# A change to a kernel

A Trainium2 kernel in raw Bass. Each change is traced through the code before it is run; then its result is given, and at the end why.

## The inputs

From the reference program:

~~~python
kernel_name = 'mk_decoder_preln_d1_seqx_r4_10c95d'
~~~

The reference program's inputs, by name, type and shape:

~~~text
x: float32 [16, 128, 512]
ctx_2048: float32 [16, 128, 512]
L0_attn_wq: float32 [2048, 512]
L0_attn_wk: float32 [2048, 512]
L0_attn_wv: float32 [2048, 512]
L0_attn_wo: float32 [512, 2048]
L0_attn_q_norm_w: float32 [128]
L0_attn_k_norm_w: float32 [128]
L0_attn_rope_cos: float32 [512, 64]
L0_attn_rope_sin: float32 [512, 64]
L0_xattn_w: float32 [512]
L0_xattn_u: float32 [512]
L0_ffn_gate_w: float32 [16, 512]
L0_ffn_w1: float32 [16, 704, 512]
L0_ffn_w2: float32 [16, 512, 352]
L0_ffn_shared_w1: float32 [1408, 512]
L0_ffn_shared_w2: float32 [512, 704]
~~~

## The kernel

This version passes the check below. Parts that the changes do not touch are left out, as marked.

~~~python
from contextlib import ExitStack
import concourse.bass as bass
from concourse import mybir
F32 = mybir.dt.float32
F32R = mybir.dt.float32r
ACT = mybir.ActivationFunctionType
ALU = mybir.AluOpType
AX = mybir.AxisListType
P = 128
B, T, D = 16, 128, 512
NH, DH = 16, 128
E, TOPK, I = 16, 6, 352
NE = E + 2
KC = D // P
HG = 2
NG = NH // HG
IP = 384
IC = IP // P
NQ = B // 2
WCOLS = KC * 2 * I + IC * D
PIECE = WCOLS // B
QK_COLS, V_COLS = KC * 512, KC * 256
W2_AT = KC * 2 * I
NSTEP_B, NSTEP_F = NG * B, NE * B
LN_EPS, RMS_EPS = 1e-5, 1e-6
SCALE, CAP = DH ** -0.5, 50.0
NEG = -1e38
TERMS = ((0, 0), (0, 1), (1, 0))
def wait(eng, sem, count):
    if not isinstance(count, int) or count > 0:
        eng.wait_ge(sem, count)
def build(nc, x, ctxT, weights, qw, kw, cos2, sin2, wkv_w, wkv_u, gateT, out):
    xT_att = nc.dram_tensor("xT_att", (B, P, 2 * D), F32, kind="Internal").ap()
    xT_ffn = nc.dram_tensor("xT_ffn", (B, P, 2 * D), F32, kind="Internal").ap()
    with ExitStack() as ctx:
        def sb(name, shape, dt=F32):
            return ctx.enter_context(nc.sbuf_tensor(name, shape, dt))
        def sem(name):
            return ctx.enter_context(nc.semaphore(name))
        xres = sb("xres", [P, B, D])
# ... lines 41 to 43 left out
        ident = sb("ident", [P, P])
        comb = sb("comb", [P, NE, B])
        expo = sb("expo", [P, 4])
        st6 = sb("st6", [P, 2, 2, 6])
        mv = sb("mv", [P, 2, 2, 2])
        rstd = sb("rstd", [P, 2, 2])
        xn = sb("xn", [P, 2, 2, D])
        stage = sb("stage", [P, 2, 2, D], F32R)
        qkT = sb("qkT", [P, 2, 512], F32R)
        vE = sb("vE", [P, 2, 2, HG, 130], F32R)
        pT = sb("pT", [P, 2, HG, T], F32R)
        oT = sb("oT", [P, 2, HG, T], F32R)
        hT = sb("hT", [P, 2, IP], F32R)
        rope = sb("rope", [P, NH * DH])
# ... lines 58 to 64 left out
        def seg(name):
            return sb(name, [P, KC * 2, T + 1])
        kS, oS, a2, e2, e2v, pS, qS, wrst = (seg(n) for n in ("kS", "oS", "a2", "e2", "e2v", "pS", "qS", "wrst"))
        dE, aA, vS = (sb(n, [P, KC * 2, T]) for n in ("dE", "aA", "vS"))
        wcol = sb("wcol", [P, KC])
# ... lines 70 to 74 left out
        mx, sm, rsm, cnt = (sb(n, [P, B]) for n in ("mx", "sm", "rsm", "cnt"))
        def flat(t):
            return t[:, :, :].rearrange("p a b -> p (a b)")
        sq, rot = flat(a2)[:, 0:512], flat(e2)[:, 0:512]
        th, ex, on = flat(e2v)[:, 0:256], flat(pS)[:, 0:256], flat(qS)[:, 0:256]
        tg, a1, hid = flat(kS)[:, 0:I], flat(oS)[:, 0:I], flat(a2)[:, 0:IP]
        sin_in = [flat(kS)[:, 0:NH * DH // 2], flat(oS)[:, 0:NH * DH // 2]]
        qw_in, kw_in = flat(dE)[:, 0:DH], flat(aA)[:, 0:DH]
        bank = [ctx.enter_context(nc.psum_tensor(f"bank{i}", [P, 512], F32)) for i in range(8)]
        piece_in = [sem("piece_in0"), sem("piece_in1")]
        piece_hi, piece_lo = sem("piece_hi"), sem("piece_lo")
        stats_done, aggr_done, rstd_done, ln_done = sem("stats_done"), sem("aggr_done"), sem("rstd_done"), sem("ln_done")
        var_done = sem("var_done")
        ident_done = sem("ident_done")
        sites = []
        def wait_apart(dve, sem_, count):
            wait(dve, sem_, count)
            if not isinstance(count, int):
                sites.append(sem_)
                dve.tensor_copy(hold[:, len(sites):len(sites) + 1], hold[:, 0:1])
        def ln_stats(dve, k, b, slot):
            for j in range(2):
                dve.bn_stats(st6[:, slot, j, :], xres[:, b + j, :]).then_inc(stats_done, 1)
            for j in range(2):
                wait_apart(dve, stats_done, 2 * k + j + 1)
                dve.bn_aggr(mv[:, slot, j, :], st6[:, slot, j, :]).then_inc(aggr_done, 1)
            dve.wait_ge(aggr_done, 2 * k + 2)
            dve.tensor_scalar(rstd[:, slot, :], mv[:, slot, :, 1], LN_EPS, None, ALU.add).then_inc(var_done, 1)
        def ln_pool(pool, k, slot):
            pool.wait_ge(var_done, k + 1)
            pool.tensor_tensor(rstd[:, slot, :], rstd[:, slot, :], expo[:, 0:2], ALU.pow).then_inc(rstd_done, 1)
        def ln_norm(dve, k, b, slot):
            dve.wait_ge(rstd_done, k + 1)
            for j in range(2):
                dve.tensor_scalar(xn[:, slot, j, :], xres[:, b + j, :], mv[:, slot, j, 0:1],
                                  rstd[:, slot, j:j + 1], ALU.subtract, ALU.mult).then_inc(ln_done, 1)
        def transposes(pe, out, src, done):
            for c in range(KC):
                last = pe.transpose(out[:, c * P:(c + 1) * P], src(c), ident[:, :])
            last.then_inc(done, 1)
        def piece_act(act, even, par, gpar, at):
            act.wait_ge(piece_in[par], 8 * even + 16)
            act.activation(w_hl[0][:, gpar, at], raw[:, par, :], ACT.Copy).then_inc(piece_hi, 1)
        def piece_pool(pool, number, par, gpar, at):
            pool.wait_ge(piece_hi, number + 1)
            pool.tensor_tensor(w_hl[1][:, gpar, at], raw[:, par, :], w_hl[0][:, gpar, at].bitcast(F32),
                               ALU.subtract).then_inc(piece_lo, 1)
        def looped(eng, body, n):
            body(0)
            with eng.Fori(1, n) as q:
                body(q)
        ld_x0, ld_x1, ld_x, ld_c, ld_t, consts = sem("ld_x0"), sem("ld_x1"), sem("ld_x"), sem("ld_c"), sem("ld_t"), sem("consts")
        trA, hiA, loA, stA, tabs = sem("trA"), sem("hiA"), sem("loA"), sem("stA"), sem("tabs")
        def normed_pairs(eng, step):
            step(-1, True, False)
            step(0, True, True)
            with eng.Fori(1, NQ - 1) as q:
                step(q, True, True)
            step(NQ - 1, False, True)
        with nc.Block() as block:
            @block.sync
            def _(sp):
                xt = x.rearrange("b t d -> t b d")
                for at, done in ((slice(0, 2), ld_x0), (slice(2, 4), ld_x1), (slice(4, B), ld_x)):
                    sp.dma_start(xres[:, at, :], xt[:, at, :]).then_inc(done, 16)
                for par in range(2):
                    sp.dma_start(raw[:, par, :], weights[par]).then_inc(piece_in[par], 16)
                half = NH * DH // 2
                for dst, src in ((rope[:, :], cos2), (sin_in[0], sin2[0:half]), (sin_in[1], sin2[half:]),
                                 (qw_in, qw), (kw_in, kw)):
                    sp.dma_start(dst, src.partition_broadcast(P)).then_inc(ld_t, 16)
                for dst, src in ((wcol[:, :], wkv_w), (ucol[:, :], wkv_u), (flat(gate), gateT)):
                    sp.dma_start(dst, src).then_inc(ld_c, 16)
                def store(q):
                    for j in range(2):
                        sp.wait_ge(hiA, 2 * q + j + 1)
                        sp.wait_ge(loA, 2 * q + j + 1)
                        sp.dma_start(xT_att[2 * q + j],
                                     stage[:, j, :, :].rearrange("p h n -> p (h n)").bitcast(F32)).then_inc(stA, 16)
                with sp.Fori(0, NQ - 1) as q:
                    store(q)
                    for par in range(2):
                        sp.wait_ge(piece_lo, 2 * q + par + 1)
                        sp.dma_start(raw[:, par, :], weights[2 * q + 2 + par]).then_inc(piece_in[par], 16)
                store(NQ - 1)
                sp.wait_ge(stA, 16 * B)
            @block.scalar
            def _(act):
                def body(q):
                    for j in range(2):
                        act.wait_ge(trA, 2 * q + j + 1)
                        if j == 0:
                            wait(act, stA, 32 * q)
                        act.activation(stage[:, j, 0, :], bank[j][:, :], ACT.Copy).then_inc(hiA, 1)
                    for par in range(2):
                        piece_act(act, 2 * q, par, 0, bass.ds((2 * q + par) * PIECE, PIECE))
                looped(act, body, NQ)
            @block.gpsimd
            def _(pool):
                pool.memset(expo[:, :], -0.5).then_inc(consts, 1)
                pool.memset(ident[:, :], 0.0).then_inc(consts, 1)
                pool.wait_ge(consts, 2)
                pool.affine_select(out=ident[:, :], in_=ident[:, :], compare_op=ALU.not_equal, fill=1.0, base=0,
                                   pattern=[[-1, P]], channel_multiplier=1).then_inc(ident_done, 1)
                pool.memset(mask[:, :, :], 1.0).then_inc(consts, 1)
                pool.memset(kscale[:, :], SCALE / CAP).then_inc(consts, 1)
                pool.memset(hold[:, :], 0.0).then_inc(consts, 1)
                pool.wait_ge(consts, 5)
                pool.affine_select(out=mask[:, :, :], in_=mask[:, :, :], compare_op=ALU.is_ge, fill=0.0, base=0,
                                   pattern=[[0, HG], [1, T]], channel_multiplier=-1).then_inc(consts, 1)
                pool.memset(comb[:, E:NE, :], 0.5).then_inc(consts, 1)
                for par in range(2):
                    pool.memset(vE[:, par, 0, :, 128:129].bitcast(F32), 1.0).then_inc(consts, 1)
                    pool.memset(vE[:, par, 0, :, 129:130].bitcast(F32), 0.0).then_inc(consts, 1)
                    pool.memset(vE[:, par, 1, :, 128:130].bitcast(F32), 0.0).then_inc(consts, 1)
                def step(q, front, mid):
                    if front:
                        ln_pool(pool, q + 1, 0)
                    if mid:
                        for par in range(2):
                            piece_pool(pool, 2 * q + par, par, 0, bass.ds((2 * q + par) * PIECE, PIECE))
                normed_pairs(pool, step)
            @block.vector
            def _(dve):
                dve.wait_ge(consts, 5)
                def step(q, front, mid):
                    if front:
                        if isinstance(q, int):
                            dve.wait_ge((ld_x0, ld_x1)[q + 1], 16)
                        else:
                            dve.wait_ge(ld_x, 16)
                        ln_stats(dve, q + 1, 2 * q + 2, 0)
                    if mid:
                        for j in range(2):
                            dve.wait_ge(hiA, 2 * q + j + 1)
                            dve.tensor_tensor(stage[:, j, 1, :], bank[j][:, :], stage[:, j, 0, :].bitcast(F32),
                                              ALU.subtract).then_inc(loA, 1)
                    if front:
                        ln_norm(dve, q + 1, 2 * q + 2, 0)
                normed_pairs(dve, step)
            @block.tensor
            def _(pe):
                pe.wait_ge(ident_done, 1)
                def step(q, front, mid):
                    if front:
                        for j in range(2):
                            pe.wait_ge(ln_done, 2 * q + j + 3)
                            if mid:
                                pe.wait_ge(hiA, 2 * q + j + 1)
                                pe.wait_ge(loA, 2 * q + j + 1)
                            transposes(pe, bank[j], lambda c: xn[:, 0, j, c * P:(c + 1) * P], trA)
                normed_pairs(pe, step)
# ... lines 227 to 234 left out
        S_, OT_, V_, Y_, O_, QT_ = bank[2:8]
# ... lines 236 to 252 left out
        with nc.Block() as block:
            @block.sync
            def _(sp):
                def step(s, par, b, first, fw, bw, front, mid, back, tail):
                    if not front:
                        return
                    wait(sp, v_done, s - 1)
                    sp.dma_start(xT[:, par, :, :].rearrange("p h n -> p (h n)").bitcast(F32),
                                 xT_att[b]).then_inc(xT_in[par], 16)
                    wait(sp, piece_lo, B + s - 1)
                    sp.dma_start(raw[:, par, :], weights[s + B]).then_inc(piece_in[par], 16)
                attention(sp, step)
# ... lines 265 to 364 left out
            def _(dve):
                def step(s, par, b, first, fw, bw, front, mid, back, tail):
# ... lines 367 to 378 left out
                    if tail:
                        dve.wait_ge(wo_done, s - 2)
                        bb = b - 3 if not isinstance(b, int) else (b - 3) % B
                        dve.tensor_tensor(xres[:, bb, :], xres[:, bb, :], Y_[:, :], ALU.add).then_inc(acc_done, 1)
                    if back:
                        dve.wait_ge(pv_done, s - 1)
                        av = O_[:, 0:HG * 130].rearrange("p (h n) -> p h n", h=HG)
                        dve.reciprocal(rden[:, :], av[:, :, DH]).then_inc(rden_done, 1)
                        dve.wait_ge(rden_done, s - 1)
                        dve.tensor_tensor(heads(on), av[:, :, 0:DH],
                                          rden[:, :].unsqueeze(2).to_broadcast([P, HG, DH]),
                                          ALU.mult).then_inc(on_done, 1)
                    if front:
                        dve.wait_ge(pw_done, s + 1)
                        dve.wait_ge(k_out, s + 1)
                        for h in range(HG):
                            at = first * (HG * DH // B) + h * DH
                            dve.scalar_tensor_tensor(out=rot[:, h * DH:(h + 1) * DH],
                                                     in0=bank[par][:, h * DH:(h + 1) * DH], scalar=rr[:, h:h + 1],
                                                     in1=rope[:, bass.ds(at, DH)], op0=ALU.mult,
                                                     op1=ALU.mult).then_inc(rot_done, 1)
                        dve.wait_ge(v_hi, s + 1)
                        dve.tensor_tensor(vE[:, par, 1, :, 0:DH], heads(V_[:, 0:256]),
                                          vE[:, par, 0, :, 0:DH].bitcast(F32), ALU.subtract).then_inc(v_lo, 1)
                    if back:
                        dve.wait_ge(oT_hi, s - 1)
                        dve.tensor_tensor(oT[:, 1, :, :], heads(OT_[:, 0:256]), oT[:, 0, :, :].bitcast(F32),
                                          ALU.subtract).then_inc(oT_lo, 1)
                    if mid:
                        dve.wait_ge(p_hi, s)
                        dve.tensor_tensor(pT[:, 1, :, :], heads(ex), pT[:, 0, :, :].bitcast(F32),
                                          ALU.subtract).then_inc(p_lo, 1)
                half = NH * DH // 2
                dve.wait_ge(ld_t, 80)
                dve.tensor_tensor(rope[:, :], rope[:, :], rope[:, :], ALU.mult).then_inc(tabs, 1)
                for i in range(2):
                    dve.tensor_tensor(sin_in[i], sin_in[i], sin_in[i], ALU.mult).then_inc(tabs, 1)
                dve.tensor_tensor(qw_in, qw_in, kw_in, ALU.mult).then_inc(tabs, 1)
                dve.wait_ge(tabs, 4)
                for i in range(2):
                    part = rope[:, i * half:(i + 1) * half]
                    dve.tensor_tensor(part, part, sin_in[i], ALU.add).then_inc(tabs, 1)
                dve.wait_ge(tabs, 6)
                all_heads = rope[:, :].rearrange("p (h d) -> p h d", h=NH)
                dve.tensor_tensor(all_heads, all_heads, qw_in.unsqueeze(1).to_broadcast([P, NH, DH]),
                                  ALU.mult).then_inc(tabs, 1)
                attention(dve, step)
            @block.gpsimd
            def _(pool):
                def step(s, par, b, first, fw, bw, front, mid, back, tail):
                    if front:
                        pool.wait_ge(ms_done, s + 1)
                        pool.tensor_tensor(rr[:, :], rr[:, :], expo[:, :], ALU.pow).then_inc(pw_done, 1)
                        wait(pool, th_done, 2 * s - 2)
                        pool.wait_ge(pw_done, s + 1)
                        pool.tensor_tensor(rk[:, par, :], rr[:, HG:4], kscale[:, :], ALU.mult).then_inc(rms_done, 1)
                        piece_pool(pool, s + B, par, 1 - fw, bass.ds(b * PIECE, PIECE))
                    if mid:
                        pool.wait_ge(ex_done, s)
                        pool.tensor_tensor(heads(ex), heads(ex), mask[:, :, :], ALU.mult).then_inc(mask_done, 1)
                attention(pool, step)
        (consW, trK, kT_in, o_scan, d2_done, e2a_done, d_done, emin, amin, a2_done, e2_done, aA_done, dE_done,
# ... lines 441 to 448 left out
        LN_W, LN_LAST = NQ, 2 * NQ - 1
        def mixed_pairs(eng, step):
            step(-1, True, False, False)
            step(0, True, True, False)
            with eng.Fori(1, NQ - 1) as q:
                step(q, True, True, True)
            step(NQ - 1, False, True, True)
            step(NQ, False, False, True)
        def call_front(q):
            return LN_W + (max(2 * q + 1, 0) if isinstance(q, int) else 2 * q + 1)
        def call_back(q):
            return LN_W + (min(2 * q, LN_LAST) if isinstance(q, int) else 2 * q)
        with nc.Block() as block:
            @block.sync
            def _(sp):
                def step(q, front, mid, back):
                    if front:
                        wait(sp, trY, 2 * q + 2)
                        sp.dma_start(vS[:, :, :].rearrange("p a t -> p (a t)"), ctxT[q + 1]).then_inc(v_in, 16)
                    if back:
                        for j in range(2):
                            sp.wait_ge(hiW, 2 * q + j - 1)
                            sp.wait_ge(loW, 2 * q + j - 1)
                            sp.dma_start(xT_ffn[2 * q + j - 2],
                                         stage[:, j, :, :].rearrange("p h n -> p (h n)").bitcast(F32))\
                                .then_inc(stW, 16)
                mixed_pairs(sp, step)
                sp.wait_ge(stW, 16 * B)
            @block.tensor
            def _(pe):
                def step(q, front, mid, back):
                    if back:
                        for j in range(2):
                            pe.wait_ge(ln_done, 2 * call_back(q) + j + 1)
                            transposes(pe, bank[4 + j], lambda c: xn[:, 1, j, c * P:(c + 1) * P], trX)
                    if front:
                        for j in range(2):
                            pe.wait_ge(ln_done, 2 * call_front(q) + j + 1)
                            wait(pe, kT_in, 2 * q + 2)
                            transposes(pe, bank[j], lambda c: xn[:, 0, j, c * P:(c + 1) * P], trK)
                    if mid:
                        pe.wait_ge(y_done, q + 1)
                        for j in range(2):
                            transposes(pe, bank[2 + j], lambda c: vS[:, 2 * c + j, :], trY)
                    if back:
                        if isinstance(q, int) and q == 1:
                            pe.wait_ge(gate_w, 2)
                        for j in range(2):
                            pe.wait_ge(hiW, 2 * q + j - 1)
                            pe.wait_ge(loW, 2 * q + j - 1)
                            n = 0
                            for c in range(KC):
                                for a, w in TERMS:
                                    last = pe.matmul(bank[6][:, j * E:(j + 1) * E],
                                                     stage[:, j, a, c * P:(c + 1) * P], gate_hl[:, w, c, :],
                                                     start=n == 0, stop=n == 11)
                                    n += 1
                            last.then_inc(lg_done, 1)
                pe.wait_ge(gate_w, 2)
                mixed_pairs(pe, step)
            @block.scalar
            def _(act):
                act.activation(gate_hl[:, 0, :, :], gate[:, :, :], ACT.Copy).then_inc(gate_w, 1)
                def step(q, front, mid, back):
                    if mid:
                        act.wait_ge(d2_done, 4 * q + 4)
                        act.activation(a2[:, :, 1:T + 1], a2[:, :, 1:T + 1], ACT.Exp).then_inc(a2_done, 1)
                        act.wait_ge(e2a_done, q + 1)
                        act.activation(e2[:, :, 1:T + 1], e2[:, :, 1:T + 1], ACT.Exp).then_inc(e2_done, 1)
                        act.wait_ge(amin, q + 1)
                        act.activation(aA[:, :, :], aA[:, :, :], ACT.Exp).then_inc(aA_done, 1)
                        act.wait_ge(emin, q + 1)
                        act.activation(dE[:, :, :], dE[:, :, :], ACT.Exp).then_inc(dE_done, 1)
                    if back:
                        for j in range(2):
                            act.wait_ge(trX, 2 * q + j - 1)
                            if isinstance(q, int) and q == 1:
                                pass
                            elif j == 0:
                                act.wait_ge(stW, 32 * q - 32)
                                act.wait_ge(lg_done, 2 * q - 2)
                            act.activation(stage[:, j, 0, :], bank[4 + j][:, :], ACT.Copy).then_inc(hiW, 1)
                    if front:
                        for j in range(2):
                            act.wait_ge(trK, 2 * q + j + 3)
                            act.activation(cj(kS, j)[:, :, 1:T + 1],
                                           bank[j][:, :].rearrange("p (c t) -> p c t", c=KC),
                                           ACT.Copy).then_inc(kT_in, 1)
                    if back:
                        act.wait_ge(lg_done, 2 * q)
                        act.activation(lg[:, :, :].rearrange("p b e -> p (b e)")[:, bass.ds((2 * q - 2) * E, 2 * E)],
                                       bank[6][:, 0:2 * E], ACT.Copy).then_inc(lg_in, 1)
                act.wait_ge(consW, 1)
                mixed_pairs(act, step)
            @block.gpsimd
            def _(pool):
                def step(q, front, mid, back):
                    if mid:
                        pool.wait_ge(o_scan, q + 1)
                        pool.tensor_tensor(e2[:, :, 1:T + 1], kS[:, :, 1:T + 1], oS[:, :, 1:T + 1],
                                           ALU.subtract).then_inc(e2a_done, 1)
                    if back:
                        ln_pool(pool, call_back(q), 1)
                    if front:
                        ln_pool(pool, call_front(q), 0)
                    if mid:
                        pool.wait_ge(e2_done, q + 1)
                        pool.wait_ge(v_in, 16 * q + 16)
                        pool.tensor_tensor(e2v[:, :, 1:T + 1], e2[:, :, 1:T + 1], vS[:, :, :],
                                           ALU.mult).then_inc(e2v_done, 1)
                        pool.wait_ge(dE_done, q + 1)
                        pool.wait_ge(e2v_done, q + 1)
                        pool.tensor_tensor(vS[:, :, :], dE[:, :, :], vS[:, :, :], ALU.mult).then_inc(ev_done, 1)
                        pool.wait_ge(qscan, q + 1)
                        pool.tensor_tensor(qS[:, :, 0:T], qS[:, :, 0:T], aA[:, :, :], ALU.mult).then_inc(qm_done, 1)
                pool.wait_ge(consW, 5)
                mixed_pairs(pool, step)
            @block.vector
            def _(dve):
                dve.memset(flat(kS), NEG).then_inc(consW, 1)
                dve.memset(flat(a2), 0.0).then_inc(consW, 1)
                dve.memset(flat(e2), 0.0).then_inc(consW, 1)
                dve.memset(flat(e2v), 0.0).then_inc(consW, 1)
                dve.memset(flat(wrst), 0.0).then_inc(consW, 1)
                dve.wait_ge(consW, 5)
                for c in range(KC):
                    seg_c = wrst[:, 2 * c:2 * c + 2, :]
                    dve.tensor_scalar(seg_c, seg_c, wcol[:, c:c + 1], None, ALU.add).then_inc(consW, 1)
                dve.wait_ge(consW, 5 + KC)
                dve.memset(wrst[:, :, 0:1], NEG).then_inc(consW, 1)
                dve.wait_ge(gate_w, 1)
                dve.tensor_tensor(gate_hl[:, 1, :, :], gate[:, :, :], gate_hl[:, 0, :, :].bitcast(F32),
                                  ALU.subtract).then_inc(gate_w, 1)
                dve.wait_ge(consW, 6 + KC)
                def step(q, front, mid, back):
                    if mid:
                        dve.wait_ge(kT_in, 2 * q + 2)
                        dve.tensor_tensor_scan(flat(oS), flat(wrst), flat(kS), NEG, ALU.add, ALU.max)\
                            .then_inc(o_scan, 1)
                        dve.wait_ge(o_scan, q + 1)
                        for c in range(KC):
                            at = slice(2 * c, 2 * c + 2)
                            dve.scalar_tensor_tensor(out=a2[:, at, 1:T + 1], in0=oS[:, at, 0:T],
                                                     scalar=wcol[:, c:c + 1], in1=oS[:, at, 1:T + 1], op0=ALU.add,
                                                     op1=ALU.subtract).then_inc(d2_done, 1)
                        for c in range(KC):
                            at = slice(2 * c, 2 * c + 2)
                            dve.scalar_tensor_tensor(out=dE[:, at, :], in0=kS[:, at, 1:T + 1],
                                                     scalar=ucol[:, c:c + 1], in1=oS[:, at, 0:T], op0=ALU.add,
                                                     op1=ALU.subtract).then_inc(d_done, 1)
                        dve.wait_ge(d_done, 4 * q + 4)
                        dve.tensor_scalar(aA[:, :, :], dE[:, :, :], -1.0, 0.0, ALU.mult, ALU.min).then_inc(amin, 1)
                        dve.wait_ge(amin, q + 1)
                        dve.tensor_scalar(dE[:, :, :], dE[:, :, :], 0.0, None, ALU.min).then_inc(emin, 1)
                    if back:
                        for j in range(2):
                            dve.wait_ge(trY, 2 * q + j - 1)
                            dve.tensor_tensor(xres[:, 2 * q + j - 2, :], xres[:, 2 * q + j - 2, :],
                                              bank[2 + j][:, :], ALU.add).then_inc(res_done, 1)
                        wait_apart(dve, res_done, 2 * q)
                        ln_stats(dve, call_back(q), 2 * q - 2, 1)
                    if front:
                        ln_stats(dve, call_front(q), 2 * q + 2, 0)
                    if mid:
                        dve.wait_ge(a2_done, q + 1)
                        dve.wait_ge(e2_done, q + 1)
                        dve.tensor_tensor_scan(flat(qS), flat(a2), flat(e2), 0.0, ALU.mult, ALU.add)\
                            .then_inc(qscan, 1)
                        dve.wait_ge(e2v_done, q + 1)
                        dve.tensor_tensor_scan(flat(pS), flat(a2), flat(e2v), 0.0, ALU.mult, ALU.add)\
                            .then_inc(pscan, 1)
                    if back:
                        ln_norm(dve, call_back(q), 2 * q - 2, 1)
                    if front:
                        ln_norm(dve, call_front(q), 2 * q + 2, 0)
                    if mid:
                        dve.wait_ge(aA_done, q + 1)
                        dve.wait_ge(pscan, q + 1)
                        dve.tensor_tensor(pS[:, :, 0:T], pS[:, :, 0:T], aA[:, :, :], ALU.mult).then_inc(pm_done, 1)
                        dve.wait_ge(dE_done, q + 1)
                        dve.wait_ge(ev_done, q + 1)
                        dve.wait_ge(qm_done, q + 1)
                        dve.tensor_tensor(dE[:, :, :], qS[:, :, 0:T], dE[:, :, :], ALU.add).then_inc(den_done, 1)
                        dve.wait_ge(pm_done, q + 1)
                        dve.tensor_tensor(pS[:, :, 0:T], pS[:, :, 0:T], vS[:, :, :], ALU.add).then_inc(num_done, 1)
                        dve.wait_ge(den_done, q + 1)
                        dve.reciprocal(dE[:, :, :], dE[:, :, :]).then_inc(rec_done, 1)
                        dve.wait_ge(rec_done, q + 1)
                        dve.wait_ge(num_done, q + 1)
                        dve.tensor_tensor(vS[:, :, :], pS[:, :, 0:T], dE[:, :, :], ALU.mult).then_inc(y_done, 1)
                    if back:
                        for j in range(2):
                            dve.wait_ge(hiW, 2 * q + j - 1)
                            dve.tensor_tensor(stage[:, j, 1, :], bank[4 + j][:, :], stage[:, j, 0, :].bitcast(F32),
                                              ALU.subtract).then_inc(loW, 1)
                mixed_pairs(dve, step)
        (mx_done, lgs_done, ex16, sm_done, rs_done, pr_done, m8_done, gt_done, eq_done, cnt_done, run_done,
         rank_done, left_done, sel_done, selg_done, comb_done) = (
             sem(n) for n in ("mx_done", "lgs_done", "ex16", "sm_done", "rs_done", "pr_done", "m8_done", "gt_done",
                              "eq_done", "cnt_done", "run_done", "rank_done", "left_done", "sel_done", "selg_done",
                              "comb_done"))
        def routing(dve):
            over = lambda t: t.unsqueeze(2).to_broadcast([P, B, E])
            dve.memset(flat(run), 1.0).then_inc(run_done, 1)
            dve.reduce_max(mx[:, :], lg[:, :, :], AX.X).then_inc(mx_done, 1)
            dve.wait_ge(run_done, 1)
            dve.memset(run[:, :, 0:1], 0.0).then_inc(run_done, 1)
            dve.wait_ge(mx_done, 1)
            dve.tensor_tensor(lg[:, :, :], lg[:, :, :], over(mx[:, :]), ALU.subtract).then_inc(lgs_done, 1)
            dve.wait_ge(ex16, 1)
            dve.reduce_sum(sm[:, :], pr[:, :, :], AX.X).then_inc(sm_done, 1)
            dve.wait_ge(sm_done, 1)
            dve.reciprocal(rsm[:, :], sm[:, :]).then_inc(rs_done, 1)
            dve.wait_ge(rs_done, 1)
            dve.tensor_tensor(pr[:, :, :], pr[:, :, :], over(rsm[:, :]), ALU.mult).then_inc(pr_done, 1)
            dve.wait_ge(pr_done, 1)
            for b in range(B):
# ... lines 666 to 673 left out
            dve.wait_ge(run_done, 2)
            dve.tensor_tensor_scan(flat(rank), flat(run), flat(eq), 0.0, ALU.mult, ALU.add).then_inc(rank_done, 1)
            dve.wait_ge(rank_done, 1)
            dve.wait_ge(cnt_done, 1)
# ... lines 678 to 690 left out
        GATE, UP, HT_, YF = bank[0:2], bank[2:4], bank[4], bank[5:7]
        PF = B * (NG + 1)
# ... lines 693 to 706 left out
        with nc.Block() as block:
            @block.sync
            def _(sp):
                def step(s, par, b, fw, bw, front, back, split):
                    if not front:
                        return
                    if split:
                        sp.wait_ge(piece_lo, PF + s - 1)
                        sp.dma_start(raw[:, par, :], weights[s + PF]).then_inc(piece_in[par], 16)
                    else:
                        sp.wait_ge(u_done, s - 1)
                    sp.dma_start(xT[:, par, :, :].rearrange("p h n -> p (h n)").bitcast(F32),
                                 xT_ffn[b]).then_inc(fT_in[par], 16)
                experts(sp, step)
# ... lines 721 to 758 left out
            def _(act):
                def step(s, par, b, fw, bw, front, back, split):
                    if back:
                        act.wait_ge(ht_done, s)
                        act.activation(hT[:, 0, :], HT_[:, 0:IP], ACT.Copy).then_inc(hT_hi, 1)
                    if front:
                        act.wait_ge(g_done, s + 1)
                        wait(act, a1_done, s)
                        act.activation(tg, GATE[par][:, 0:I], ACT.Tanh, scale=0.5).then_inc(tg_done, 1)
                    if front and split:
                        act.wait_ge(u_done, s + 1)
                        piece_act(act, s + PF - par, par, 1 - fw, bass.ds(b * PIECE, PIECE))
                act.wait_ge(lgs_done, 1)
                act.activation(pr[:, :, :], lg[:, :, :], ACT.Exp).then_inc(ex16, 1)
                experts(act, step)
            @block.gpsimd
            def _(pool):
                def step(s, par, b, fw, bw, front, back, split):
                    if front and split:
                        piece_pool(pool, s + PF, par, 1 - fw, bass.ds(b * PIECE, PIECE))
                experts(pool, step)
                with pool.Fori(0, B) as b:
                    pool.wait_ge(added, b + NSTEP_F - B + 1)
                    pool.dma_start(out[b], xres[:, b, :]).then_inc(stored, 16)
                pool.wait_ge(stored, 16 * B)
            @block.vector
            def _(dve):
                dve.memset(hid[:, I:IP], 0.0)
                routing(dve)
                def step(s, par, b, fw, bw, front, back, split):
                    if back:
                        dve.wait_ge(hT_hi, s)
                        dve.tensor_tensor(hT[:, 1, :], HT_[:, 0:IP], hT[:, 0, :].bitcast(F32),
                                          ALU.subtract).then_inc(hT_lo, 1)
                    if front:
                        dve.wait_ge(tg_done, s + 1)
                        dve.scalar_tensor_tensor(out=a1, in0=tg, scalar=1.0, in1=GATE[par][:, 0:I], op0=ALU.add,
                                                 op1=ALU.mult).then_inc(a1_done, 1)
                        if isinstance(s, int) and s == 0:
                            dve.wait_ge(comb_done, 1)
                        dve.wait_ge(u_done, s + 1)
                        dve.wait_ge(a1_done, s + 1)
                        wait(dve, ht_done, s)
                        dve.scalar_tensor_tensor(out=hid[:, 0:I], in0=UP[par][:, 0:I],
                                                 scalar=flat(comb)[:, bass.ds(s, 1)], in1=a1, op0=ALU.mult,
                                                 op1=ALU.mult).then_inc(hid_done, 1)
                    if back:
                        dve.wait_ge(yF_done, s)
                        bb = b - 1 if not isinstance(b, int) else (b - 1) % B
                        dve.tensor_tensor(xres[:, bb, :], xres[:, bb, :], YF[1 - par][:, :],
                                          ALU.add).then_inc(added, 1)
                experts(dve, step)
def kernel(**inputs):
# ... lines 812 to 816 left out
    def chunks(m):
        return m.reshape(-1, P, m.shape[1]).transpose(1, 0, 2).reshape(P, -1)
# ... lines 819 to 822 left out
        used = [chunks(qk), chunks(a["L0_attn_wv"][r].T), chunks(a["L0_attn_wo"][:, r].T)]
# ... lines 824 to 833 left out
        groups.append(np.concatenate([chunks(up.T), chunks(w2)], axis=1))
    weights = np.stack(groups).reshape(len(groups), P, B, PIECE).transpose(0, 2, 1, 3).reshape(-1, P, PIECE)
    arrays = {
        "x": a["x"],
        "ctxT": a["ctx_2048"].reshape(NQ, 2, T, KC, P).transpose(0, 4, 3, 1, 2).reshape(NQ, P, KC * 2 * T),
        "weights": weights,
        "qw": a["L0_attn_q_norm_w"],
        "kw": a["L0_attn_k_norm_w"],
        "cos2": np.repeat(a["L0_attn_rope_cos"][:NH], 2, axis=1).reshape(-1),
        "sin2": np.repeat(a["L0_attn_rope_sin"][:NH], 2, axis=1).reshape(-1),
        "wkv_w": a["L0_xattn_w"].reshape(KC, P).T,
        "wkv_u": a["L0_xattn_u"].reshape(KC, P).T,
        "gateT": chunks(a["L0_ffn_gate_w"].T),
    }
    feed, args = {}, []
    for name, v in arrays.items():
        v = np.ascontiguousarray(v)
        feed[f"in_{name}"] = v
        args.append(nc.dram_tensor(f"in_{name}", v.shape, mybir.dt.from_np(v.dtype), kind="ExternalInput").ap())
    args.append(nc.dram_tensor("out_x", (B, T, D), F32, kind="ExternalOutput").ap())
# ... lines 854 to 857 left out
~~~

## The check

Each version is built for the chip and then run in the instruction-level simulator with its race detector on. The run must end, and the outputs must be finite and agree with the reference within bounds. A version can fail by a data race, a semaphore race, a deadlock, NaN or inf, wrong values, a read of memory that it has not written, or a refusal by the build. The simulator fills memory that was never written with NaN and refuses most reads of bytes that still belong to an earlier tile.

## Change 1, to the kernel above

~~~diff
--- before.py
+++ after.py
@@ -29,7 +29,7 @@
 def wait(eng, sem, count):
     if not isinstance(count, int) or count > 0:
         eng.wait_ge(sem, count)
-def build(nc, x, ctxT, weights, qw, kw, cos2, sin2, wkv_w, wkv_u, gateT, out):
+def build(nc, x, ctxT, weights, qw, kw, cos, sin, wkv_w, wkv_u, gateT, out):
     xT_att = nc.dram_tensor("xT_att", (B, P, 2 * D), F32, kind="Internal").ap()
     xT_ffn = nc.dram_tensor("xT_ffn", (B, P, 2 * D), F32, kind="Internal").ap()
     with ExitStack() as ctx:
@@ -47,6 +47,7 @@
         st6 = sb("st6", [P, 2, 2, 6])
         mv = sb("mv", [P, 2, 2, 2])
         rstd = sb("rstd", [P, 2, 2])
+        nmean = sb("nmean", [P, 2, 2])
         xn = sb("xn", [P, 2, 2, D])
         stage = sb("stage", [P, 2, 2, D], F32R)
         qkT = sb("qkT", [P, 2, 512], F32R)
@@ -78,13 +79,13 @@
         sq, rot = flat(a2)[:, 0:512], flat(e2)[:, 0:512]
         th, ex, on = flat(e2v)[:, 0:256], flat(pS)[:, 0:256], flat(qS)[:, 0:256]
         tg, a1, hid = flat(kS)[:, 0:I], flat(oS)[:, 0:I], flat(a2)[:, 0:IP]
-        sin_in = [flat(kS)[:, 0:NH * DH // 2], flat(oS)[:, 0:NH * DH // 2]]
+        cos_in, sin_in = flat(kS)[:, 0:NH * DH // 2], flat(oS)[:, 0:NH * DH // 2]
         qw_in, kw_in = flat(dE)[:, 0:DH], flat(aA)[:, 0:DH]
         bank = [ctx.enter_context(nc.psum_tensor(f"bank{i}", [P, 512], F32)) for i in range(8)]
         piece_in = [sem("piece_in0"), sem("piece_in1")]
         piece_hi, piece_lo = sem("piece_hi"), sem("piece_lo")
         stats_done, aggr_done, rstd_done, ln_done = sem("stats_done"), sem("aggr_done"), sem("rstd_done"), sem("ln_done")
-        var_done = sem("var_done")
+        var_done, mean_done, nm_done = sem("var_done"), sem("mean_done"), sem("nm_done")
         ident_done = sem("ident_done")
         sites = []
         def wait_apart(dve, sem_, count):
@@ -99,15 +100,19 @@
                 wait_apart(dve, stats_done, 2 * k + j + 1)
                 dve.bn_aggr(mv[:, slot, j, :], st6[:, slot, j, :]).then_inc(aggr_done, 1)
             dve.wait_ge(aggr_done, 2 * k + 2)
+            dve.tensor_scalar(nmean[:, slot, :], mv[:, slot, :, 0], -1.0, None, ALU.mult).then_inc(mean_done, 1)
             dve.tensor_scalar(rstd[:, slot, :], mv[:, slot, :, 1], LN_EPS, None, ALU.add).then_inc(var_done, 1)
         def ln_pool(pool, k, slot):
             pool.wait_ge(var_done, k + 1)
             pool.tensor_tensor(rstd[:, slot, :], rstd[:, slot, :], expo[:, 0:2], ALU.pow).then_inc(rstd_done, 1)
-        def ln_norm(dve, k, b, slot):
-            dve.wait_ge(rstd_done, k + 1)
+            pool.wait_ge(mean_done, k + 1)
+            pool.wait_ge(rstd_done, k + 1)
+            pool.tensor_tensor(nmean[:, slot, :], nmean[:, slot, :], rstd[:, slot, :], ALU.mult).then_inc(nm_done, 1)
+        def ln_norm(act, k, b, slot):
+            act.wait_ge(nm_done, k + 1)
             for j in range(2):
-                dve.tensor_scalar(xn[:, slot, j, :], xres[:, b + j, :], mv[:, slot, j, 0:1],
-                                  rstd[:, slot, j:j + 1], ALU.subtract, ALU.mult).then_inc(ln_done, 1)
+                act.activation(xn[:, slot, j, :], xres[:, b + j, :], ACT.Identity, bias=nmean[:, slot, j:j + 1],
+                               scale=rstd[:, slot, j:j + 1]).then_inc(ln_done, 1)
         def transposes(pe, out, src, done):
             for c in range(KC):
                 last = pe.transpose(out[:, c * P:(c + 1) * P], src(c), ident[:, :])
@@ -139,9 +144,7 @@
                     sp.dma_start(xres[:, at, :], xt[:, at, :]).then_inc(done, 16)
                 for par in range(2):
                     sp.dma_start(raw[:, par, :], weights[par]).then_inc(piece_in[par], 16)
-                half = NH * DH // 2
-                for dst, src in ((rope[:, :], cos2), (sin_in[0], sin2[0:half]), (sin_in[1], sin2[half:]),
-                                 (qw_in, qw), (kw_in, kw)):
+                for dst, src in ((cos_in, cos), (sin_in, sin), (qw_in, qw), (kw_in, kw)):
                     sp.dma_start(dst, src.partition_broadcast(P)).then_inc(ld_t, 16)
                 for dst, src in ((wcol[:, :], wkv_w), (ucol[:, :], wkv_u), (flat(gate), gateT)):
                     sp.dma_start(dst, src).then_inc(ld_c, 16)
@@ -160,15 +163,19 @@
                 sp.wait_ge(stA, 16 * B)
             @block.scalar
             def _(act):
-                def body(q):
-                    for j in range(2):
-                        act.wait_ge(trA, 2 * q + j + 1)
-                        if j == 0:
-                            wait(act, stA, 32 * q)
-                        act.activation(stage[:, j, 0, :], bank[j][:, :], ACT.Copy).then_inc(hiA, 1)
-                    for par in range(2):
-                        piece_act(act, 2 * q, par, 0, bass.ds((2 * q + par) * PIECE, PIECE))
-                looped(act, body, NQ)
+                def step(q, front, mid):
+                    if mid:
+                        for j in range(2):
+                            act.wait_ge(trA, 2 * q + j + 1)
+                            if j == 0:
+                                wait(act, stA, 32 * q)
+                            act.activation(stage[:, j, 0, :], bank[j][:, :], ACT.Copy).then_inc(hiA, 1)
+                    if front:
+                        ln_norm(act, q + 1, 2 * q + 2, 0)
+                    if mid:
+                        for par in range(2):
+                            piece_act(act, 2 * q, par, 0, bass.ds((2 * q + par) * PIECE, PIECE))
+                normed_pairs(act, step)
             @block.gpsimd
             def _(pool):
                 pool.memset(expo[:, :], -0.5).then_inc(consts, 1)
@@ -209,8 +216,6 @@
                             dve.wait_ge(hiA, 2 * q + j + 1)
                             dve.tensor_tensor(stage[:, j, 1, :], bank[j][:, :], stage[:, j, 0, :].bitcast(F32),
                                               ALU.subtract).then_inc(loA, 1)
-                    if front:
-                        ln_norm(dve, q + 1, 2 * q + 2, 0)
                 normed_pairs(dve, step)
             @block.tensor
             def _(pe):
@@ -408,20 +413,21 @@
                         dve.wait_ge(p_hi, s)
                         dve.tensor_tensor(pT[:, 1, :, :], heads(ex), pT[:, 0, :, :].bitcast(F32),
                                           ALU.subtract).then_inc(p_lo, 1)
-                half = NH * DH // 2
-                dve.wait_ge(ld_t, 80)
-                dve.tensor_tensor(rope[:, :], rope[:, :], rope[:, :], ALU.mult).then_inc(tabs, 1)
-                for i in range(2):
-                    dve.tensor_tensor(sin_in[i], sin_in[i], sin_in[i], ALU.mult).then_inc(tabs, 1)
+                dve.wait_ge(ld_t, 64)
+                dve.tensor_tensor(cos_in, cos_in, cos_in, ALU.mult).then_inc(tabs, 1)
+                dve.tensor_tensor(sin_in, sin_in, sin_in, ALU.mult).then_inc(tabs, 1)
                 dve.tensor_tensor(qw_in, qw_in, kw_in, ALU.mult).then_inc(tabs, 1)
+                dve.wait_ge(tabs, 3)
+                dve.tensor_tensor(cos_in, cos_in, sin_in, ALU.add).then_inc(tabs, 1)
                 dve.wait_ge(tabs, 4)
-                for i in range(2):
-                    part = rope[:, i * half:(i + 1) * half]
-                    dve.tensor_tensor(part, part, sin_in[i], ALU.add).then_inc(tabs, 1)
+                squares = cos_in.rearrange("p (h i) -> p h i", h=NH)
+                norms = qw_in.rearrange("p (i two) -> p i two", two=2)
+                factors = rope[:, :].rearrange("p (h i two) -> p h i two", h=NH, two=2)
+                for two in range(2):
+                    dve.tensor_tensor(factors[:, :, :, two], squares,
+                                      norms[:, :, two].unsqueeze(1).to_broadcast([P, NH, DH // 2]),
+                                      ALU.mult).then_inc(tabs, 1)
                 dve.wait_ge(tabs, 6)
-                all_heads = rope[:, :].rearrange("p (h d) -> p h d", h=NH)
-                dve.tensor_tensor(all_heads, all_heads, qw_in.unsqueeze(1).to_broadcast([P, NH, DH]),
-                                  ALU.mult).then_inc(tabs, 1)
                 attention(dve, step)
             @block.gpsimd
             def _(pool):
@@ -511,14 +517,27 @@
                 act.activation(gate_hl[:, 0, :, :], gate[:, :, :], ACT.Copy).then_inc(gate_w, 1)
                 def step(q, front, mid, back):
                     if mid:
-                        act.wait_ge(d2_done, 4 * q + 4)
-                        act.activation(a2[:, :, 1:T + 1], a2[:, :, 1:T + 1], ACT.Exp).then_inc(a2_done, 1)
+                        act.wait_ge(d_done, 4 * q + 4)
+                        wait(act, pm_done, q)
+                        wait(act, qm_done, q)
+                        act.activation(aA[:, :, :], dE[:, :, :], ACT.Relu).then_inc(amin, 1)
+                        act.wait_ge(amin, q + 1)
+                        act.activation(dE[:, :, :], dE[:, :, :], ACT.Relu, scale=-1.0).then_inc(emin, 1)
+                        act.wait_ge(d2_done, q + 1)
+                        for c in range(KC):
+                            at = slice(2 * c, 2 * c + 2)
+                            act.activation(a2[:, at, 1:T + 1], a2[:, at, 1:T + 1], ACT.Exp,
+                                           bias=wcol[:, c:c + 1]).then_inc(a2_done, 1)
                         act.wait_ge(e2a_done, q + 1)
                         act.activation(e2[:, :, 1:T + 1], e2[:, :, 1:T + 1], ACT.Exp).then_inc(e2_done, 1)
-                        act.wait_ge(amin, q + 1)
-                        act.activation(aA[:, :, :], aA[:, :, :], ACT.Exp).then_inc(aA_done, 1)
+                        act.activation(aA[:, :, :], aA[:, :, :], ACT.Exp, scale=-1.0).then_inc(aA_done, 1)
+                    if back:
+                        ln_norm(act, call_back(q), 2 * q - 2, 1)
+                    if front:
+                        ln_norm(act, call_front(q), 2 * q + 2, 0)
+                    if mid:
                         act.wait_ge(emin, q + 1)
-                        act.activation(dE[:, :, :], dE[:, :, :], ACT.Exp).then_inc(dE_done, 1)
+                        act.activation(dE[:, :, :], dE[:, :, :], ACT.Exp, scale=-1.0).then_inc(dE_done, 1)
                     if back:
                         for j in range(2):
                             act.wait_ge(trX, 2 * q + j - 1)
@@ -545,6 +564,8 @@
                 def step(q, front, mid, back):
                     if mid:
                         pool.wait_ge(o_scan, q + 1)
+                        pool.tensor_tensor(a2[:, :, 1:T + 1], oS[:, :, 0:T], oS[:, :, 1:T + 1],
+                                           ALU.subtract).then_inc(d2_done, 1)
                         pool.tensor_tensor(e2[:, :, 1:T + 1], kS[:, :, 1:T + 1], oS[:, :, 1:T + 1],
                                            ALU.subtract).then_inc(e2a_done, 1)
                     if back:
@@ -556,11 +577,12 @@
                         pool.wait_ge(v_in, 16 * q + 16)
                         pool.tensor_tensor(e2v[:, :, 1:T + 1], e2[:, :, 1:T + 1], vS[:, :, :],
                                            ALU.mult).then_inc(e2v_done, 1)
+                        pool.wait_ge(qscan, q + 1)
+                        pool.wait_ge(aA_done, q + 1)
+                        pool.tensor_tensor(qS[:, :, 0:T], qS[:, :, 0:T], aA[:, :, :], ALU.mult).then_inc(qm_done, 1)
                         pool.wait_ge(dE_done, q + 1)
                         pool.wait_ge(e2v_done, q + 1)
                         pool.tensor_tensor(vS[:, :, :], dE[:, :, :], vS[:, :, :], ALU.mult).then_inc(ev_done, 1)
-                        pool.wait_ge(qscan, q + 1)
-                        pool.tensor_tensor(qS[:, :, 0:T], qS[:, :, 0:T], aA[:, :, :], ALU.mult).then_inc(qm_done, 1)
                 pool.wait_ge(consW, 5)
                 mixed_pairs(pool, step)
             @block.vector
@@ -588,18 +610,9 @@
                         dve.wait_ge(o_scan, q + 1)
                         for c in range(KC):
                             at = slice(2 * c, 2 * c + 2)
-                            dve.scalar_tensor_tensor(out=a2[:, at, 1:T + 1], in0=oS[:, at, 0:T],
-                                                     scalar=wcol[:, c:c + 1], in1=oS[:, at, 1:T + 1], op0=ALU.add,
-                                                     op1=ALU.subtract).then_inc(d2_done, 1)
-                        for c in range(KC):
-                            at = slice(2 * c, 2 * c + 2)
                             dve.scalar_tensor_tensor(out=dE[:, at, :], in0=kS[:, at, 1:T + 1],
                                                      scalar=ucol[:, c:c + 1], in1=oS[:, at, 0:T], op0=ALU.add,
                                                      op1=ALU.subtract).then_inc(d_done, 1)
-                        dve.wait_ge(d_done, 4 * q + 4)
-                        dve.tensor_scalar(aA[:, :, :], dE[:, :, :], -1.0, 0.0, ALU.mult, ALU.min).then_inc(amin, 1)
-                        dve.wait_ge(amin, q + 1)
-                        dve.tensor_scalar(dE[:, :, :], dE[:, :, :], 0.0, None, ALU.min).then_inc(emin, 1)
                     if back:
                         for j in range(2):
                             dve.wait_ge(trY, 2 * q + j - 1)
@@ -610,21 +623,23 @@
                     if front:
                         ln_stats(dve, call_front(q), 2 * q + 2, 0)
                     if mid:
-                        dve.wait_ge(a2_done, q + 1)
+                        dve.wait_ge(a2_done, KC * q + KC)
                         dve.wait_ge(e2_done, q + 1)
                         dve.tensor_tensor_scan(flat(qS), flat(a2), flat(e2), 0.0, ALU.mult, ALU.add)\
                             .then_inc(qscan, 1)
                         dve.wait_ge(e2v_done, q + 1)
                         dve.tensor_tensor_scan(flat(pS), flat(a2), flat(e2v), 0.0, ALU.mult, ALU.add)\
                             .then_inc(pscan, 1)
-                    if back:
-                        ln_norm(dve, call_back(q), 2 * q - 2, 1)
-                    if front:
-                        ln_norm(dve, call_front(q), 2 * q + 2, 0)
                     if mid:
                         dve.wait_ge(aA_done, q + 1)
                         dve.wait_ge(pscan, q + 1)
                         dve.tensor_tensor(pS[:, :, 0:T], pS[:, :, 0:T], aA[:, :, :], ALU.mult).then_inc(pm_done, 1)
+                    if back:
+                        for j in range(2):
+                            dve.wait_ge(hiW, 2 * q + j - 1)
+                            dve.tensor_tensor(stage[:, j, 1, :], bank[4 + j][:, :], stage[:, j, 0, :].bitcast(F32),
+                                              ALU.subtract).then_inc(loW, 1)
+                    if mid:
                         dve.wait_ge(dE_done, q + 1)
                         dve.wait_ge(ev_done, q + 1)
                         dve.wait_ge(qm_done, q + 1)
@@ -636,11 +651,6 @@
                         dve.wait_ge(rec_done, q + 1)
                         dve.wait_ge(num_done, q + 1)
                         dve.tensor_tensor(vS[:, :, :], pS[:, :, 0:T], dE[:, :, :], ALU.mult).then_inc(y_done, 1)
-                    if back:
-                        for j in range(2):
-                            dve.wait_ge(hiW, 2 * q + j - 1)
-                            dve.tensor_tensor(stage[:, j, 1, :], bank[4 + j][:, :], stage[:, j, 0, :].bitcast(F32),
-                                              ALU.subtract).then_inc(loW, 1)
                 mixed_pairs(dve, step)
         (mx_done, lgs_done, ex16, sm_done, rs_done, pr_done, m8_done, gt_done, eq_done, cnt_done, run_done,
          rank_done, left_done, sel_done, selg_done, comb_done) = (
@@ -839,8 +849,8 @@
         "weights": weights,
         "qw": a["L0_attn_q_norm_w"],
         "kw": a["L0_attn_k_norm_w"],
-        "cos2": np.repeat(a["L0_attn_rope_cos"][:NH], 2, axis=1).reshape(-1),
-        "sin2": np.repeat(a["L0_attn_rope_sin"][:NH], 2, axis=1).reshape(-1),
+        "cos": a["L0_attn_rope_cos"][:NH].reshape(-1),
+        "sin": a["L0_attn_rope_sin"][:NH].reshape(-1),
         "wkv_w": a["L0_xattn_w"].reshape(KC, P).T,
         "wkv_u": a["L0_xattn_u"].reshape(KC, P).T,
         "gateT": chunks(a["L0_ffn_gate_w"].T),
~~~

### Trace

1. The hunks in order:
 - The signature takes `cos`, `sin` in place of `cos2`, `sin2`.
 - A new buffer `nmean` [P,2,2] adds 16 bytes per partition.
 - `cos_in` (in kS) and `sin_in` (in oS) replace the list.
 - Semaphores `mean_done` and `nm_done` are added.
 - `ln_stats` also writes `nmean`, `ln_pool` also multiplies it by `rstd`, and `ln_norm` moves from Vector to Scalar.
 - Block 1 loads four tables. Its Scalar body becomes a `step` with `ln_norm`, and its Vector loses `ln_norm`.
 - Block 2's table preparation changes (`tabs`, rope).
 - Block 3's Scalar does the Relu, the biased Exp and `ln_norm`; Pool writes a2; the qS product moves earlier.
 - Block 3's Vector loses the a2, aA and dE clips and `ln_norm`; the loW subtraction moves before the denominator.
 - The host arrays change.

2. Operands. `act.activation(..., ACT.Identity, bias=nmean[:, slot, j:j + 1], scale=rstd[...])` takes [128,1] pointer operands; the Trainium skill's ScalarE page gives `func(scale*in + bias)` with such pointers. With nmean = -mean*rstd the result is (x-mean)*rstd. The new Pool operands are all in SBUF. `cos_in` is 16*64 = 1024 columns of a segment of 8*129 = 1032, so it fits.

3. What waits left Vector in block 1? The removed `ln_norm(dve, q + 1, 2 * q + 2, 0)` carried `dve.wait_ge(rstd_done, k + 1)`. It also made Vector itself the reader of mv and rstd. What remains on Vector is `consts` 5, `ld_x0`/`ld_x1`/`ld_x`, the `stats_done` and `aggr_done` waits inside `ln_stats`, and `hiA` in mid.

4. First trips on Vector in block 1.
 - `step(-1, True, False)`: `ld_x0` 16, then `ln_stats(dve, 0, 0, 0)`. It writes nmean[:,0,:] (mean_done = 1) and rstd[:,0,:] (var_done = 1). There is no mid.
 - `step(0, True, True)`: front comes first. It waits for `ld_x1` 16, then runs `ln_stats(dve, 1, 2, 0)`: stats, the waits stats_done 3 and 4, aggr_done 4, then writes nmean[:,0,:] and rstd[:,0,:] again. The `hiA` wait comes only after this.

 The slot is 0 both times, because every block 1 call passes `0`.

5. Who uses slot 0 meanwhile?
 - Pool, k=0: after var_done 1, `pool.tensor_tensor(rstd[:, slot, :], rstd[:, slot, :], ...pow)` reads and writes rstd slot 0. After mean_done 1 and rstd_done 1 it reads and writes nmean slot 0, giving nm_done 1.
 - Scalar, k=0: after nm_done 1 it reads nmean and rstd slot 0 twice, giving ln_done 1 and 2.

 Does any Vector wait before its second write of slot 0 follow those accesses? `ld_x1` is a DMA completion from the Sync queue, with no dependence on Pool. stats_done and aggr_done are raised by Vector alone. `consts` was met before. So nothing orders Pool's pow for k=0, or Scalar's read for k=0, against Vector's writes for k=1.

6. Does Pool's side close it? Pool's next wait is `var_done, k + 1` = 2 for k=1, which orders Vector's second write before Pool's second pow, the other direction. Vector is also free to add LN_EPS into rstd before Pool's first pow has read it. The Trainium skill's overview says engines run in parallel and meet only through semaphores. The race stands.

7. A middle trip, q=3. Before `ln_stats(4, 8, 0)` Vector has passed step 2's mid: `hiA` 5 and 6. Those copies follow trA 5 and 6, hence ln_done 5 and 6, which are tile pair k=2. The pair k=3 is normalised by Scalar in its step 2, after the hiA increments. So k=3's reads of nmean and rstd are again not covered when k=4's values are written. Every trip lags by one. The last step, q=7, has no front.

8. Remaining block 1 questions. Does Scalar overwrite xn slot 0 while the PE reads it? `ln_norm` for q+1 follows `act.wait_ge(trA, 2 * q + j + 1)` for j=1, so pair q's transposes have finished. Could the new order hang? Scalar's step(-1) gives ln_done 1,2; PE step(-1) gives trA 1,2; Scalar step 0 mid then proceeds. Neither fails.

9. Block 2 tables: `tabs` takes 3, then 1, then 2 increments, with waits at 3, 4 and 6; each reader is behind its writer, and `ld_t` counts 4*16 = 64. Whether left-out lines of `step` or `attention` wait on a `tabs` total cannot be told.

10. Block 3, the same slot question. Slot 0: before `ln_stats(dve, call_front(0), 2, 0)`, with call 9, Vector waited for `kT_in` 2. That follows trK 1,2, hence ln_done for call 8, hence Scalar's reads. Slot 1: in the preceding step Vector waited for `hiW` on both j, which follows trX and the slot 1 ln_done. Both slots are ordered here, unlike block 1.

11. Block 3 buffers.
 - aA: Scalar writes after `pm_done` q and `qm_done` q, so the earlier readers are done.
 - dE: the first Relu reads it after `d_done` 4q+4; the second overwrites it after amin.
 - a2: Pool writes after `o_scan` q+1, and Vector issued that scan after waiting for pscan of the previous trip.
 - kS: Scalar's write of the next pair follows its waits on d_done and e2a_done.
 - The a2 counts are KC = 4 per trip, matched by `KC * q + KC`.
 - `hiW` moved before y: Scalar's hiW needs trX, stW 32q-32 and lg_done 2q-2, none dependent on y_done of this trip, so no cycle appears.

12. Weighing. The certain fault is in block 1, met on the first two trips: Vector's rewrite of rstd and nmean slot 0 for k=1 is not ordered with Pool's read-modify-write and Scalar's read for k=0. Wrong normalised values could follow, but the race detector should meet the unordered accesses first. The semaphores involved each have a single incrementing queue, so a semaphore race is less likely. The forecast is a data race.

Verdict before the run: it fails with a data race (chance of passing: 4 in 100).

### Result

The version failed with a data race.

~~~text
RaceCondition: Single-core race (core 0)
WRITE(nmean) without proper synchronization with prior op READ(nmean) which is Activation instruction #1, but this WRITE is only synchronized with Activation instructions through #0.
Prior Instruction I-115 : ACT Activation wait:S[nm_done]>=1 out=[dt.float32@xn_set:[[2048, 128], [1, 512]]] in=[dt.float32@xres_set:[[8192, 128], [1, 512]], dt.float32@nmean_set:[[4, 128], [1, 1]], dt.float32@rstd_set:[[4, 128], [1, 1]], 0] func=ActivationFunctionType.Identity  update:S[ln_done]++1
Current Instruction I-295 : DVE TensorScalarPtr wait:S[aggr_done]>=4 out=[dt.float32@nmean_set:[[4, 128], [1, 2]]] in=[dt.float32@mv_set:[[8, 128], [2, 2]], -1] op0=AluOpType.mult reverse0=False op1=AluOpType.bypass reverse1=False apply_transpose=False is_tensor_scalar_addr=False is_scalar_tensor_tensor=False is_tensor_tensor_scan=False negate_second_output=False  update:S[mean_done]++1
~~~

## Trying a fix

Steps 4 to 6 found it: I-295 is Vector's k=1 `nmean` write, held only by `aggr_done` 4, and I-115 is Scalar's k=0 read. A repair must supply a wait for `ln_done` 2k; block 1 alone lacks it, per step 10.

~~~diff
--- before.py
+++ after.py
@@ -211,4 +211,5 @@
                         else:
                             dve.wait_ge(ld_x, 16)
+                        wait(dve, ln_done, 2 * q + 2)
                         ln_stats(dve, q + 1, 2 * q + 2, 0)
                     if mid:
~~~

With k = q + 1, `ln_done` 2q + 2 means Scalar has read both columns of pair k-1, which also follows Pool's power and product. Scalar reaches that count using only Vector's work through step q-1, so no cycle appears. At q = -1 the helper emits no wait. The remaining risk is a hidden fault in blocks 2 and 3, chiefly a left-out wait on `tabs`, whose total falls from 7 to 6; the printed orders there hold. Chance of passing: 87 in 100.

The patched version passed the check.

The run confirms that the wait removes the reported race and that no fault stopped this version; it was not run on a chip. It cures the fault, with more order than needed: `bn_stats` and `bn_aggr` touch neither `nmean` nor `rstd`, yet now give up their overlap with Scalar's previous normalisation. "held only by `aggr_done` 4" is too narrow: Vector had also passed `ld_x1` and `stats_done` 4. "must supply a wait for `ln_done` 2k" is too strict: any wait that follows those reads would order the writes, such as one for `trA` 2k, and in block 3 `kT_in` and `hiW` do this without a direct wait for `ln_done`. The forecast's `tabs` risk rested on left-out lines.

## Why change 1 failed

A slot may be rewritten only after its last reader has finished, and a reader on another engine is followed only through a semaphore. The rule comes from the Trainium skill's overview: engines run in parallel, and unsynchronised access to the same memory is a real hazard. Before the change, Vector's own `ln_norm` read `rstd` after `dve.wait_ge(rstd_done, k + 1)`. That put Pool's pow ahead of Vector's next write; `nmean` did not exist. A chip could normalise with wrong statistics, depending on timing (not run).

The trace in hindsight. The forecast of a data race was right. Steps 4 to 6 decided it, and they hold. The failing run confirms the `nmean` pair of Vector and Scalar. Its message does not name a race on `rstd` or one with Pool, but the wait covers those too, because Scalar's reads follow `nm_done`. The pass of the patched version settles, for the simulator, the doubts on hangs and on the reordered buffers in steps 8, 10 and 11. It also settles the open remark of step 9 on `tabs`.

To carry over. When the last reader of a reused slot moves from the writer's engine to another, list the waits that left with it, and check that the next write of that slot is ordered after the new reader's completion, by a direct wait or through a chain of waits.
